# A change to a kernel

A Trainium2 kernel in raw Bass for eight cores. Each change is traced through the code before it is run; then its result is given, and at the end why.

## The inputs

From the reference program:

~~~python
kernel_name = 'mk_sandwich_d1_jaxref_1024_9f56c7'
def setup_inputs(seed: int = 0):
    np.random.seed(seed)
    _w = jnp.asarray
    def _L0_attn_setup():
        import jax, jax.numpy as jnp
        import numpy as np
        EPS = 1e-06
        def _phi(x):
            return jax.nn.elu(x) + 1.0
        key = jax.random.key(seed)
        k1, k2, k3, k4, k5 = jax.random.split(key, 5)
        B, S, H, Dh = (4, 4096, 16, 64)
        E = H * Dh
        query = jax.random.normal(k1, (B, S, E), dtype=jnp.float32)
        scale = 1.0 / np.sqrt(Dh)
        Wq = jax.random.normal(k2, (H, Dh, Dh), dtype=jnp.float32) * scale
        Wk = jax.random.normal(k3, (H, Dh, Dh), dtype=jnp.float32) * scale
        Wv = jax.random.normal(k4, (H, Dh, Dh), dtype=jnp.float32) * scale
        Wo = jax.random.normal(k5, (E, E), dtype=jnp.float32) * (1.0 / np.sqrt(E))
        return {'query': query, 'Wq': Wq, 'Wk': Wk, 'Wv': Wv, 'Wo': Wo}
    _L0_attn_in = _L0_attn_setup()
    def _L0_ffn_setup():
        import jax, jax.numpy as jnp
        import numpy as np
        D_MODEL = 1024
        key = jax.random.key(seed)
        k_x, k_w, k_a1, k_a2 = jax.random.split(key, 4)
        x = jax.random.normal(k_x, (4, 2048, D_MODEL), dtype=jnp.float32)
        weight = jax.random.normal(k_w, (D_MODEL, D_MODEL), dtype=jnp.float32) * 0.02
        aux_weight1 = jax.random.normal(k_a1, (D_MODEL, D_MODEL), dtype=jnp.float32) * 0.02
        aux_weight2 = jax.random.normal(k_a2, (D_MODEL, D_MODEL), dtype=jnp.float32) * 0.02
        bias = jnp.zeros((D_MODEL,), dtype=jnp.float32)
        return {'x': x, 'weight': weight, 'aux_weight1': aux_weight1, 'aux_weight2': aux_weight2, 'bias': bias}
    _L0_ffn_in = _L0_ffn_setup()
    _d = {
        "L0_attn_query": _L0_attn_in["query"],
        "L0_attn_Wq": _L0_attn_in["Wq"],
        "L0_attn_Wk": _L0_attn_in["Wk"],
        "L0_attn_Wv": _L0_attn_in["Wv"],
        "L0_attn_Wo": _L0_attn_in["Wo"],
        "L0_ffn_weight": _L0_ffn_in["weight"],
        "L0_ffn_aux_weight1": _L0_ffn_in["aux_weight1"],
        "L0_ffn_aux_weight2": _L0_ffn_in["aux_weight2"],
        "L0_ffn_bias": _L0_ffn_in["bias"],
    }
    _x0 = _d["L0_attn_query"]
    _d["L0_attn_query"] = jax.random.normal(jax.random.fold_in(jax.random.key(seed), 1), (16, 2048, 1024), dtype=_x0.dtype)
    del _x0
    return _d
~~~

## The kernel

This version passes the check below.

~~~python
import numpy as np
import concourse.bass as bass
import concourse.mybir as mybir
from concourse.bass_utils import run_bass_kernel_spmd
from contextlib import ExitStack
F32 = mybir.dt.float32
BF16 = mybir.dt.bfloat16
AF = mybir.ActivationFunctionType
ALU = mybir.AluOpType
D = 1024
NCH = 8
NCORES = 8
SEQ_PER_CORE = 2
SEQLEN = 2048
NT = SEQLEN // 128
NG = SEQ_PER_CORE * NT
ROWS = SEQ_PER_CORE * SEQLEN
EPS_LN = 1e-5
EPS_ATTN = 1e-6
ALPHA = 0.125
XNW = 132
GW = 74
B0 = 24
SLOTS = B0 + NG + 3
FIRST_Q = 8
FIRST_P = 16
NSTAGE = 2 * NCH
def k_tile(T):
    if 0 <= T < B0 + 4:
        return T
    return T - 4 if B0 + 8 <= T < B0 + 12 else None
def q_at(T):
    if 5 <= T < 17:
        return T - 5
    return T - 16 if 28 <= T < 48 else None
def den_at(T):
    s = T - B0
    if T == 17:
        return 0
    if s == 13:
        return 4
    return s // 4 + 1 if s >= 0 and s % 4 == 0 and s <= 24 and s != 12 else None
def b_tile(T):
    return T - B0 if B0 <= T < B0 + NG else None
def build_nc():
    nc = bass.Bass("TRN2", target_bir_lowering=False)
    x_d = nc.dram_tensor("x", [ROWS, D], F32, kind="ExternalInput").ap()
    wq_d = nc.dram_tensor("wq", [128, D], F32, kind="ExternalInput").ap()
    wk_d = nc.dram_tensor("wk", [128, D], F32, kind="ExternalInput").ap()
    wv_d = nc.dram_tensor("wv", [128, D], F32, kind="ExternalInput").ap()
    wo_d = nc.dram_tensor("wo", [D, D], F32, kind="ExternalInput").ap()
    wt_d = nc.dram_tensor("wt", [D, D], F32, kind="ExternalInput").ap()
    a1_d = nc.dram_tensor("a1", [D, D], F32, kind="ExternalInput").ap()
    a2_d = nc.dram_tensor("a2", [D, D], F32, kind="ExternalInput").ap()
    bias_d = nc.dram_tensor("bias", [1, D], F32, kind="ExternalInput").ap()
    eye_d = nc.dram_tensor("eye", [128, 128], F32, kind="ExternalInput").ap()
    y_d = nc.dram_tensor("y", [ROWS, D], F32, kind="ExternalOutput").ap()
    rden_d = nc.dram_tensor("rden_scratch", [NG // 4, 16, 512], BF16).ap()
    A = nc.alloc_sbuf_tensor
    wq_b = A("wq_b", [128, D], BF16)
    wk_b = A("wk_b", [128, D], BF16)
    wv_b = A("wv_b", [128, D], BF16)
    eye_b = A("eye_b", [128, 128], BF16)
    xnt = A("xnt", [128, NCH * SEQLEN], BF16)
    big_wt = A("big_wt", [128, NCH * D], BF16)
    big_a1 = A("big_a1", [128, NCH * D], BF16)
    wo_b = A("wo_b", [128, NCH * D], BF16)
    big_aq = A("big_aq", [128, 2 * NCH * D], BF16)
    first = A("first", [128, 3 * 2 * D + 2 * NCH * XNW], BF16)
    a2_b = big_aq[:, 0:NCH * D]
    q_b = big_aq[:, NCH * D:2 * NCH * D]
    p_b = big_wt
    kv_b = [big_a1[:], first[:, 0:NCH * D]]
    late = big_aq.bitcast(F32)
    x1_b = [late[:, i * D:(i + 1) * D] for i in range(5)]
    t_b = [late[:, (5 + i) * D:(6 + i) * D] for i in range(2)]
    xn2_b = [big_aq[:, (14 + i) * D:(15 + i) * D] for i in range(2)]
    xn2t_b = [A(f"xn2t_b{i}", [128, D], BF16) for i in range(2)]
    xa_b = [first.bitcast(F32)[:, i * D:(i + 1) * D] for i in range(3)]
    xn_b = [first[:, 6 * D + i * NCH * XNW:6 * D + (i + 1) * NCH * XNW] for i in range(2)]
    xn_b.append(A("xn_b2", [128, NCH * XNW], BF16)[:])
    xb_b = [A(f"xb_b{i}", [128, D], F32) for i in range(3)]
    ex_b = [A(f"ex_b{i}", [128, D], BF16) for i in range(2)]
    exq_b = [A(f"exq_b{i}", [128, D], BF16) for i in range(2)]
    kf_b = [A(f"kf_b{i}", [128, D], BF16) for i in range(2)]
    qf_b = [A(f"qf_b{i}", [128, NCH * 512], BF16) for i in range(3)]
    rdbc_b = A("rdbc_b", [128, NCH * 512], BF16)
    junk_b = A("junk_b", [128, D], BF16)
    bias_b = xb_b[NSTAGE % 3]
    den_s = A("den_s", [16, 512], F32)
    den_r = A("den_r", [128, 64], F32)
    rden_r = A("rden_r", [128, 64], BF16)
    gblk_b = A("gblk_b", [128, NCH * 128], BF16)
    gt_b = A("gt_b", [128, NCH * 128], BF16)
    zblk_b = A("zblk_b", [128, NCH * 16], BF16)
    pw_s = A("pw_s", [128, 1], F32)
    epsa_s = A("epsa_s", [128, 1], F32)
    nm1_s = A("nm1_s", [128, NG], F32)
    bn_s = [A(f"bn_s{i}", [128, 12], F32) for i in range(2)]
    ag_s = [A(f"ag_s{i}", [128, 2], F32) for i in range(2)]
    sw_s = [A(f"sw_s{i}", [128, 1], F32) for i in range(2)]
    nw_s = [A(f"nw_s{i}", [128, 1], F32) for i in range(2)]
    ve_s = A("ve_s", [128, 4], F32)
    r1_s = [A(f"r1_s{i}", [128, 1], F32) for i in range(2)]
    ss_s = [A(f"ss_s{i}", [128, 4], F32) for i in range(2)]
    r2_s = [A(f"r2_s{i}", [128, 1], F32) for i in range(2)]
    r3_s = [A(f"r3_s{i}", [128, 1], F32) for i in range(2)]
    mb3_s = [A(f"mb3_s{i}", [128, 1], F32) for i in range(2)]
    nm4_s = [A(f"nm4_s{i}", [128, 1], F32) for i in range(2)]
    r4_s = [A(f"r4_s{i}", [128, 1], F32) for i in range(2)]
    mb4_s = [A(f"mb4_s{i}", [128, 1], F32) for i in range(2)]
    PS_K = nc.alloc_psum_tensor("PS_K", [128, D], F32)
    PS_G = nc.alloc_psum_tensor("PS_G", [128, D], F32)
    PS_A = nc.alloc_psum_tensor("PS_A", [128, D], F32)
    PS_H = nc.alloc_psum_tensor("PS_H", [128, D], F32)
    ps_t = [PS_A[:, i * 512:(i + 1) * 512].bitcast(BF16) for i in range(2)]
    ps_gt = [ps_t[0], PS_G[:, 0:512].bitcast(BF16)]
    ps_kv = [PS_A, PS_G]
    def ps_den(b):
        return (PS_A if b == 0 else PS_H)[0:16, 512:1024]
    xnt3 = xnt.rearrange("p (c n) -> p c n", c=NCH)
    def chunk(buf, c, n=128):
        return buf[:, c * n:(c + 1) * n]
    def rows(g):
        return slice(g * 128, (g + 1) * 128)
    with ExitStack() as st:
        def sem(name):
            return st.enter_context(nc.semaphore(name))
        s_xa = [sem(f"xa_loaded{i}") for i in range(3)]
        s_xb = [sem(f"xb_loaded{i}") for i in range(3)]
        s_out = [sem(f"out_stored{i}") for i in range(5)]
        s_w = {n: sem(f"loaded_{n}") for n in ("eye", "wk", "wq", "wv", "a1", "a2")}
        s_ta = [sem(f"xn_transposed{i}") for i in range(2)]
        s_t2 = [sem(f"xn2_transposed{i}") for i in range(2)]
        s_den = sem("den_spread")
        s_rden = sem("rden_stored")
        s_rdbc = sem("rden_broadcast")
        g_const = sem("pool_const")
        g_s = sem("pool_small")
        g_xn = sem("pool_xn")
        g_w = sem("pool_weight_centred")
        g_r2 = sem("pool_r2")
        g_xn2 = sem("pool_xn2")
        g_m4 = sem("pool_m4")
        g_r4 = sem("pool_r4")
        g_x1 = sem("pool_x1_shifted")
        v_const = sem("dve_const")
        v_bn = sem("dve_bn")
        v_ag = sem("dve_ag")
        v_kf = sem("dve_kf")
        v_gz = sem("dve_gz")
        v_q = sem("dve_q_piece")
        v_p = sem("dve_p_piece")
        v_kv = sem("dve_kv_half")
        v_qf = sem("dve_qf")
        v_rd = sem("dve_rden")
        v_q2 = sem("dve_qf_scaled")
        v_x1 = sem("dve_x1")
        v_y = sem("dve_y")
        a_xt = sem("act_xnt")
        a_sw = sem("act_weight_sums")
        a_rk = sem("act_relu_k")
        a_ex = sem("act_exp_k")
        a_rl = sem("act_relu_q")
        a_eq = sem("act_exp_q")
        a_gt = sem("act_gt")
        a_kvt = sem("act_kvt")
        a_kv = sem("act_kv_half")
        a_den = sem("act_den")
        a_s2 = sem("act_ss2")
        a_s3 = sem("act_ss3")
        a_t = sem("act_tanh")
        a_s4 = sem("act_ss4")
        p_t1 = sem("pe_t1")
        p_k = sem("pe_k")
        p_g = sem("pe_g")
        p_gt = sem("pe_gt")
        p_kvt = sem("pe_kvt")
        p_qp = sem("pe_q_piece")
        p_pp = sem("pe_p_piece")
        p_kv = sem("pe_kv_half")
        p_q = sem("pe_q")
        p_d = sem("pe_den")
        p_a = sem("pe_a")
        p_h = sem("pe_h")
        st.enter_context(nc.allow_low_precision(
            "deliberate bf16 matmul-operand casts; fp32 accumulation and elementwise math"))
        st.enter_context(nc.allow_non_contiguous_dma("broadcasts and small spreads"))
        block = st.enter_context(nc.Block())
        def xb_index(g):
            return NSTAGE + 1 + g
        def wait_xb(e, n):
            e.wait_ge(s_xb[n % 3], 16 * (n // 3 + 1))
        def wait_xa(e, g):
            e.wait_ge(s_xa[g % 3], 16 * (g // 3 + 1))
        @block.sync
        def _(e):
            def load_a(g):
                if g >= 3:
                    e.wait_ge(g_xn, g - 2)
                e.dma_start(out=xa_b[g % 3], in_=x_d[rows(g), :]).then_inc(s_xa[g % 3], 16)
            def stage(n):
                if n >= 3:
                    e.wait_ge(g_w, n - 2)
                src = wt_d if n < NCH else wo_d
                e.dma_start(out=xb_b[n % 3][:], in_=src[rows(n % NCH), :]).then_inc(s_xb[n % 3], 16)
            def load_bias():
                e.wait_ge(g_w, NSTAGE - 2)
                e.dma_start(out=bias_b[:], in_=bias_d.broadcast_to([128, D])
                            ).then_inc(s_xb[NSTAGE % 3], 16)
            def load_b(g):
                n = xb_index(g)
                if g < 2:
                    e.wait_ge(g_w, n - 2)
                elif g == 2:
                    e.wait_ge(v_p, NCH)
                else:
                    e.wait_ge(v_x1, g - 2)
                e.dma_start(out=xb_b[n % 3][:], in_=x_d[rows(g), :]).then_inc(s_xb[n % 3], 16)
            def turn_a(g):
                t = g % NT
                e.wait_ge(g_xn, g + 1)
                e.wait_ge(p_q, t // 4 * 4 + 4)
                e.wait_ge(p_k, t + 1 if t < 2 else g - 1)
                for c in range(NCH):
                    e.dma_start_transpose(
                        out=xnt[:, c * SEQLEN + t * 128:c * SEQLEN + (t + 1) * 128],
                        in_=xn_b[g % 3][:, c * XNW + 2:c * XNW + 130]).then_inc(s_ta[g % 2], 16)
            def turn2(g):
                j = g % 2
                e.wait_ge(g_xn2, g + 1)
                if g >= 2:
                    e.wait_ge(p_h, g - 1)
                e.dma_start_transpose(out=xn2t_b[j].rearrange("p (c n) -> p c n", c=NCH),
                                      in_=xn2_b[j]).then_inc(s_t2[j], 16)
            def spread(b):
                e.wait_ge(a_den, b + 1)
                if b:
                    e.wait_ge(v_rd, b)
                e.dma_start(out=den_r[:], in_=den_s.rearrange("h (a b) -> h a b", b=64)
                            ).then_inc(s_den, 16)
            def broadcast(b):
                e.wait_ge(v_rd, b + 1)
                e.dma_start(out=rden_d[b].rearrange("h (a b) -> (h a) b", b=64), in_=rden_r[:]
                            ).then_inc(s_rden, 16)
                e.wait_ge(s_rden, 16 * (b + 1))
                if b:
                    e.wait_ge(v_q2, 4 * b)
                src = rden_d[b].rearrange("(c two) n -> two c n", two=2)
                for k in range(2):
                    e.dma_start(
                        out=rdbc_b[64 * k:64 * (k + 1), :].rearrange("p (c n) -> p c n", c=NCH),
                        in_=src[k:k + 1].broadcast_to([64, NCH, 512])).then_inc(s_rdbc, 16)
            def store(g):
                e.wait_ge(v_y, g + 1)
                e.dma_start(out=y_d[rows(g), :], in_=x1_b[g % 5]).then_inc(s_out[g % 5], 16)
            for i in range(3):
                load_a(i)
                stage(i)
            for T in range(-1, SLOTS):
                s = T - B0
                if b_tile(T - 1) is not None:
                    turn2(s - 1)
                u = k_tile(T + 1)
                if u is not None:
                    if u >= NT:
                        turn_a(u)
                    if u + 3 < NG:
                        load_a(u + 3)
                if 3 <= T + 3 < NSTAGE:
                    stage(T + 3)
                if T == NSTAGE - 2:
                    load_bias()
                if T in (NSTAGE, NSTAGE + 1):
                    load_b(T - NSTAGE)
                if T == B0 - 1:
                    load_b(2)
                b = den_at(T - 1)
                if b is not None:
                    broadcast(b)
                if s >= 0 and s + 3 < NG:
                    load_b(s + 3)
                b = den_at(T)
                if b is not None:
                    spread(b)
                if b_tile(T - 3) is not None:
                    store(s - 3)
            for i in range(5):
                e.wait_ge(s_out[i], 16 * ((NG - i + 4) // 5))
        @block.gpsimd
        def _(e):
            n_small = [0]
            def small(inst):
                inst.then_inc(g_s, 1)
                n_small[0] += 1
            def settle():
                e.wait_ge(g_s, n_small[0])
            def load(name, dst, src):
                e.dma_start(out=dst, in_=src).then_inc(s_w[name], 16)
            def big(name, dst, src):
                load(name, dst.rearrange("p (c n) -> p c n", c=NCH),
                     src.rearrange("(c p) n -> p c n", p=128))
            def rstd(k, dst, var, scale):
                ve = ve_s[:, k:k + 1]
                small(e.tensor_scalar(ve, var, scale, float(EPS_LN), ALU.mult, ALU.add))
                settle()
                return e.tensor_tensor(dst, ve, pw_s[:], ALU.pow)
            def norm1(g):
                j = g % 2
                e.wait_ge(v_ag, g + 1)
                small(rstd(0, r1_s[j][:], ag_s[j][:, 1:2], 1.0))
                small(e.tensor_scalar(nm1_s[:, g:g + 1], ag_s[j][:, 0:1], -1.0, 0.0,
                                      ALU.mult, ALU.add))
                settle()
                wait_xa(e, g)
                if g >= 3:
                    e.wait_ge(p_g, g - 2)
                xo = xn_b[g % 3].rearrange("p (c n) -> p c n", n=XNW)
                e.tensor_scalar(xo[:, :, 2:130], xa_b[g % 3].rearrange("p (c n) -> p c n", n=128),
                                nm1_s[:, g:g + 1], r1_s[j][:], ALU.add, ALU.mult).then_inc(g_xn, 1)
            def centre(n):
                j = n % 2
                e.wait_ge(a_sw, n + 1)
                small(e.tensor_scalar(nw_s[j][:], sw_s[j][:], -1.0 / D, 0.0, ALU.mult, ALU.add))
                settle()
                wait_xb(e, n)
                dst = big_wt if n < NCH else wo_b
                e.tensor_scalar(chunk(dst, n % NCH, D), xb_b[n % 3][:], nw_s[j][:], 1.0,
                                ALU.add, ALU.mult).then_inc(g_w, 1)
            def mean4(g):
                j = g % 2
                e.wait_ge(a_t, g + 1)
                if g >= 2:
                    e.wait_ge(a_s4, g - 1)
                e.tensor_scalar(nm4_s[j][:], ss_s[j][:, 2:3], -1.0 / D, 0.0,
                                ALU.mult, ALU.add).then_inc(g_m4, 1)
            def rstd4(g):
                j = g % 2
                e.wait_ge(a_s4, g + 1)
                if g >= 2:
                    e.wait_ge(v_y, g - 1)
                rstd(3, r4_s[j][:], ss_s[j][:, 3:4], 1.0 / D).then_inc(g_r4, 1)
            def shift4(g):
                j = g % 2
                e.wait_ge(g_r4, g + 1)
                e.wait_ge(g_m4, g + 1)
                small(e.tensor_scalar(mb4_s[j][:], nm4_s[j][:], r4_s[j][:], 0.0,
                                      ALU.mult, ALU.add))
                settle()
                e.wait_ge(a_s3, g + 1)
                e.wait_ge(g_xn2, g + 1)
                e.tensor_scalar(x1_b[g % 5], x1_b[g % 5], mb4_s[j][:], 1.0,
                                ALU.add, ALU.mult).then_inc(g_x1, 1)
            def rstd2(g):
                j = g % 2
                e.wait_ge(a_s2, g + 1)
                if g >= 2:
                    e.wait_ge(v_x1, g - 1)
                if g:
                    e.wait_ge(g_r2, g)
                rstd(1, r2_s[j][:], ss_s[j][:, 0:1], 1.0 / D).then_inc(g_r2, 1)
            def norm3(g):
                j = g % 2
                e.wait_ge(a_s3, g + 1)
                small(rstd(2, r3_s[j][:], ss_s[j][:, 1:2], 1.0 / D))
                settle()
                small(e.tensor_scalar(mb3_s[j][:], nm1_s[:, g:g + 1], r3_s[j][:], float(ALPHA),
                                      ALU.mult, ALU.add))
                settle()
                if g >= 2:
                    e.wait_ge(s_t2[j], 16 * (g // 2))
                e.tensor_scalar(xn2_b[j], x1_b[g % 5], r3_s[j][:], mb3_s[j][:],
                                ALU.mult, ALU.add).then_inc(g_xn2, 1)
            load("eye", eye_b[:], eye_d)
            load("wk", wk_b[:], wk_d)
            e.memset(pw_s[:], -0.5).then_inc(g_const, 1)
            for i in range(3):
                xo = xn_b[i].rearrange("p (c n) -> p c n", n=XNW)
                e.memset(xo[:, :, 0:2], 1.0).then_inc(g_const, 1)
                e.memset(xo[:, :, 130:132], 1.0).then_inc(g_const, 1)
            big("a1", big_a1, a1_d)
            load("wq", wq_b[:], wq_d)
            load("wv", wv_b[:], wv_d)
            big("a2", a2_b, a2_d)
            e.wait_ge(g_const, 7)
            norm1(0)
            for T in range(SLOTS):
                s = T - B0
                if b_tile(T - 3) is not None:
                    mean4(s - 3)
                if k_tile(T + 1) is not None:
                    norm1(k_tile(T + 1))
                if T < NSTAGE:
                    centre(T)
                if b_tile(T - 3) is not None:
                    rstd4(s - 3)
                if b_tile(T) is not None:
                    rstd2(s)
                if b_tile(T - 3) is not None:
                    shift4(s - 3)
                if b_tile(T) is not None:
                    norm3(s)
        @block.tensor
        def _(e):
            def mm(out, lhsT, rhs, start, stop):
                return e.matmul(out, lhsT, rhs, start=start, stop=stop, skip_group_check=True)
            k_free = [None]
            def t1(g):
                e.wait_ge(g_xn, g + 1)
                if g >= 2:
                    e.wait_ge(a_xt, g - 1)
                for c in range(NCH):
                    i = e.transpose(chunk(ps_t[g % 2], c), xn_b[g % 3][:, c * XNW + 2:c * XNW + 130],
                                    eye_b[:])
                i.then_inc(p_t1, 1)
            def k_feat(g):
                t = g % NT
                if g < NT:
                    e.wait_ge(a_xt, g + 1)
                else:
                    e.wait_ge(s_ta[g % 2], 16 * NCH * (t // 2 + 1))
                if k_free[0]:
                    e.wait_ge(*k_free[0])
                for c in range(NCH):
                    i = mm(chunk(PS_K, c), xnt[:, c * SEQLEN + t * 128:c * SEQLEN + (t + 1) * 128],
                           chunk(wk_b, c), True, True)
                i.then_inc(p_k, 1)
                k_free[0] = (a_ex, g + 1)
            def gram(g):
                t = g % NT
                e.wait_ge(v_kf, g + 1)
                if g == NT:
                    e.wait_ge(v_gz, 1)
                for c in range(NCH):
                    for k in range(2):
                        lo = c * XNW + (1, 66)[k]
                        i = mm(PS_G[64 * k:64 * (k + 1), c * GW:c * GW + 65],
                               kf_b[g % 2][:, c * 128 + 64 * k:c * 128 + 64 * (k + 1)],
                               xn_b[g % 3][:, lo:lo + 65], t == 0 and c in (0, 7), t == NT - 1)
                i.then_inc(p_g, 1)
            def gram_t(seq):
                e.wait_ge(v_gz, seq + 1)
                if seq == 0:
                    e.wait_ge(a_xt, NT)
                for c in range(NCH):
                    i = e.transpose(chunk(ps_gt[seq], c), chunk(gblk_b, c), eye_b[:])
                i.then_inc(p_gt, 1)
            def kv_t(seq):
                e.wait_ge(a_gt, seq + 1)
                if seq == 0:
                    e.wait_ge(s_w["wv"], 16)
                    e.wait_ge(a_den, 1)
                for c in range(NCH):
                    i = mm(chunk(ps_kv[seq], c), chunk(wv_b, c), chunk(gt_b, c), True, True)
                i.then_inc(p_kvt, 1)
            def kv_piece(seq, c):
                e.wait_ge(a_kvt, seq + 1)
                if seq == 0 and c == 0:
                    e.wait_ge(g_w, NSTAGE)
                n = seq * NCH + c
                for h in range(2):
                    if c:
                        e.wait_ge((a_kv, v_kv)[h], n)
                    mm(ps_kv[seq][:, h * 512:(h + 1) * 512], chunk(gt_b, c),
                       chunk(wo_b, c, D)[:, h * 512:(h + 1) * 512], True, True).then_inc(p_kv, 1)
            def q_half(i, h):
                if h == 0:
                    if i == 0:
                        e.wait_ge(s_w["a1"], 16)
                        e.wait_ge(g_w, NCH)
                    else:
                        e.wait_ge(v_q, i)
                for k in range(NCH):
                    r = mm(PS_H[:, h * 512:(h + 1) * 512],
                           chunk(big_a1, k, D)[:, i * 128:(i + 1) * 128],
                           chunk(big_wt, k, D)[:, h * 512:(h + 1) * 512], k == 0, k == NCH - 1)
                if h:
                    r.then_inc(p_qp, 1)
            def p_half(i, h):
                if h == 0:
                    if i == 0:
                        e.wait_ge(s_w["a2"], 16)
                        e.wait_ge(v_q, NCH)
                    else:
                        e.wait_ge(v_p, i)
                for k in range(NCH):
                    r = mm(PS_H[:, h * 512:(h + 1) * 512],
                           chunk(q_b, k, D)[:, i * 128:(i + 1) * 128],
                           chunk(a2_b, k, D)[:, h * 512:(h + 1) * 512], k == 0, k == NCH - 1)
                if h:
                    r.then_inc(p_pp, 1)
            def q_step(i):
                b, p = i % NT // 4, i % 4
                if i < NT:
                    e.wait_ge(a_xt, 4 * b + 4)
                if i == 0:
                    e.wait_ge(s_w["wq"], 16)
                e.wait_ge(*k_free[0])
                for c2 in range(2):
                    c = 2 * p + c2
                    r = mm(chunk(PS_K, c2, 512), chunk(wq_b, c),
                           xnt[:, c * SEQLEN + b * 512:c * SEQLEN + (b + 1) * 512], True, True)
                r.then_inc(p_q, 1)
                k_free[0] = (a_eq, i + 1)
            def den(b, s):
                e.wait_ge(v_qf, 4 * b + 4)
                e.wait_ge(v_gz, b // 4 + 1)
                if b == 0:
                    e.wait_ge(a_xt, NT)
                elif s < 3:
                    e.wait_ge(v_p, NCH)
                else:
                    e.wait_ge(a_t, s - 2)
                for c in range(NCH):
                    r = mm(ps_den(b), chunk(zblk_b, c, 16), chunk(qf_b[b % 3], c, 512),
                           c == 0, c == NCH - 1)
                r.then_inc(p_d, 1)
            def attend(g):
                b, seq, t = g // 4, g // NT, g % NT
                e.wait_ge(v_q2, 4 * b + 4)
                if t == 0:
                    e.wait_ge(a_kv, NCH * (seq + 1))
                    e.wait_ge(v_kv, NCH * (seq + 1))
                if g:
                    e.wait_ge(v_x1, g)
                for h in range(2):
                    for c in range(NCH):
                        lo = c * 512 + t % 4 * 128
                        r = mm(PS_A[:, h * 512:(h + 1) * 512], qf_b[b % 3][:, lo:lo + 128],
                               chunk(kv_b[seq], c, D)[:, h * 512:(h + 1) * 512],
                               c == 0, c == NCH - 1)
                r.then_inc(p_a, 1)
            def ffn(g, b):
                e.wait_ge(s_t2[g % 2], 16 * (g // 2 + 1))
                if g:
                    e.wait_ge(a_t, g)
                else:
                    e.wait_ge(v_p, NCH)
                for h in range(2):
                    if h and b is not None:
                        e.wait_ge(a_den, b + 1)
                    for c in range(NCH):
                        r = mm(PS_H[:, h * 512:(h + 1) * 512], chunk(xn2t_b[g % 2], c),
                               chunk(p_b, c, D)[:, h * 512:(h + 1) * 512], c == 0, c == NCH - 1)
                r.then_inc(p_h, 1)
            e.wait_ge(s_w["eye"], 16)
            e.wait_ge(s_w["wk"], 16)
            for T in range(SLOTS):
                s = T - B0
                last, b, i = k_tile(T - 1), den_at(T), q_at(T)
                if T < B0:
                    if T < NT:
                        t1(T)
                    if FIRST_Q <= T < FIRST_Q + NCH:
                        q_half(T - FIRST_Q, 0)
                    if FIRST_P <= T < FIRST_P + NCH:
                        p_half(T - FIRST_P, 0)
                    if i is not None:
                        q_step(i)
                    if FIRST_Q <= T < FIRST_Q + NCH:
                        q_half(T - FIRST_Q, 1)
                    if last is not None:
                        gram(last)
                    if T == 17:
                        gram_t(0)
                        den(0, s)
                    if T == 18:
                        kv_t(0)
                    if 19 <= T < 23:
                        kv_piece(0, 2 * (T - 19))
                    if FIRST_P <= T < FIRST_P + NCH:
                        p_half(T - FIRST_P, 1)
                    if 19 <= T < 23:
                        kv_piece(0, 2 * (T - 19) + 1)
                else:
                    if b_tile(T) is not None:
                        attend(s)
                    if last is not None:
                        gram(last)
                    if i is not None:
                        q_step(i)
                    if b is not None:
                        den(b, s)
                    if s == 15:
                        for c in range(NCH // 2):
                            kv_piece(1, c)
                    if b_tile(T - 2) is not None:
                        ffn(s - 2, b)
                    if s == 13:
                        gram_t(1)
                    if s == 14:
                        kv_t(1)
                    if s == 15:
                        for c in range(NCH // 2, NCH):
                            kv_piece(1, c)
                if k_tile(T) is not None:
                    k_feat(k_tile(T))
        @block.vector
        def _(e):
            def stats1(g):
                j = g % 2
                wait_xa(e, g)
                if g >= 2:
                    e.wait_ge(g_xn, g - 1)
                e.bn_stats(bn_s[j][:, 0:6], xa_b[g % 3][:, 0:512])
                e.bn_stats(bn_s[j][:, 6:12], xa_b[g % 3][:, 512:1024]).then_inc(v_bn, 1)
                e.wait_ge(v_bn, g + 1)
                e.bn_aggr(ag_s[j][:], bn_s[j][:]).then_inc(v_ag, 1)
            def kf(g):
                j = g % 2
                e.wait_ge(a_ex, g + 1)
                e.wait_ge(a_rk, g + 1)
                e.scalar_tensor_tensor(kf_b[j][:], ex_b[j][:], 1.0, kf_b[j][:], ALU.min, ALU.add
                                       ).then_inc(v_kf, 1)
            def qf(i):
                e.wait_ge(a_eq, i + 1)
                e.wait_ge(a_rl, i + 1)
                dst = chunk(qf_b[i // 4 % 3], i % 4, D)
                e.scalar_tensor_tensor(dst, exq_b[i % 2][:], 1.0, dst, ALU.min, ALU.add
                                       ).then_inc(v_qf, 1)
            def gram_out(seq):
                e.wait_ge(p_g, (seq + 1) * NT)
                if seq:
                    e.wait_ge(p_gt, seq)
                    e.wait_ge(p_d, 4 * seq)
                e.tensor_copy(
                    bass.AP(gblk_b, 0, [[1024, 64], [128, NCH], [1, 64]]),
                    bass.AP(PS_G, 1, [[1024, 64], [GW, NCH], [1, 64]]))
                e.tensor_copy(
                    bass.AP(gblk_b, 64 * 1024 + 64, [[1024, 64], [128, NCH], [1, 64]]),
                    bass.AP(PS_G, 64 * 1024, [[1024, 64], [GW, NCH], [1, 64]]))
                e.tensor_copy(bass.AP(zblk_b, 0, [[128, 64], [18, NCH]]),
                              bass.AP(PS_G, 0, [[1024, 64], [GW, NCH]]))
                e.tensor_copy(bass.AP(zblk_b, 64 * 128 + 1, [[128, 64], [18, NCH]]),
                              bass.AP(PS_G, 64 * 1024 + 64, [[1024, 64], [GW, NCH]])
                              ).then_inc(v_gz, 1)
            def q_out(i):
                e.wait_ge(p_qp, i + 1)
                e.tensor_copy(chunk(q_b, i, D), PS_H[:]).then_inc(v_q, 1)
            def p_out(i):
                e.wait_ge(p_pp, i + 1)
                if i == 0:
                    wait_xb(e, NSTAGE)
                e.scalar_tensor_tensor(chunk(p_b, i, D), bias_b[:], 1.0 / (ALPHA * D), PS_H[:],
                                       ALU.mult, ALU.add).then_inc(v_p, 1)
            def kv_out(seq, c):
                e.wait_ge(p_kv, 2 * (seq * NCH + c) + 2)
                e.tensor_copy(chunk(kv_b[seq], c, D)[:, 512:1024], ps_kv[seq][:, 512:1024]
                              ).then_inc(v_kv, 1)
            def recip(b):
                e.wait_ge(s_den, 16 * (b + 1))
                if b:
                    e.wait_ge(s_rden, 16 * b)
                e.reciprocal(rden_r[:], den_r[:]).then_inc(v_rd, 1)
            def scale_q(b):
                e.wait_ge(s_rdbc, 32 * (b + 1))
                e.wait_ge(p_d, b + 1)
                for p in range(4):
                    e.tensor_tensor(chunk(qf_b[b % 3], p, D), chunk(qf_b[b % 3], p, D),
                                    chunk(rdbc_b, p, D), ALU.mult).then_inc(v_q2, 1)
            def resid(g):
                e.wait_ge(p_a, g + 1)
                wait_xb(e, xb_index(g))
                e.wait_ge(g_r2, g + 1)
                if g >= 5:
                    e.wait_ge(s_out[g % 5], 16 * (g // 5))
                e.scalar_tensor_tensor(x1_b[g % 5], PS_A[:], r2_s[g % 2][:],
                                       xb_b[xb_index(g) % 3][:], ALU.mult, ALU.add
                                       ).then_inc(v_x1, 1)
            def finish(g):
                e.wait_ge(g_x1, g + 1)
                e.wait_ge(g_r4, g + 1)
                e.scalar_tensor_tensor(x1_b[g % 5], t_b[g % 2], r4_s[g % 2][:], x1_b[g % 5],
                                       ALU.mult, ALU.add).then_inc(v_y, 1)
            e.memset(gblk_b[:], 0.0).then_inc(v_const, 1)
            e.memset(zblk_b[:], 0.0).then_inc(v_const, 1)
            e.memset(epsa_s[:], float(EPS_ATTN)).then_inc(v_const, 1)
            e.wait_ge(v_const, 3)
            stats1(0)
            for T in range(SLOTS):
                s = T - B0
                if k_tile(T + 1) is not None:
                    stats1(k_tile(T + 1))
                if k_tile(T - 1) is not None:
                    kf(k_tile(T - 1))
                if T == 17:
                    gram_out(0)
                if s == 13:
                    gram_out(1)
                b = den_at(T - 1)
                if b is not None:
                    recip(b)
                if T < B0 and q_at(T) is not None:
                    qf(q_at(T))
                if 19 <= T < 23:
                    kv_out(0, 2 * (T - 19))
                if FIRST_Q <= T < FIRST_Q + NCH:
                    q_out(T - FIRST_Q)
                if FIRST_P <= T < FIRST_P + NCH:
                    p_out(T - FIRST_P)
                if 19 <= T < 23:
                    kv_out(0, 2 * (T - 19) + 1)
                if b_tile(T) is not None:
                    resid(s)
                if T >= B0 and q_at(T) is not None:
                    qf(q_at(T))
                if s == 15:
                    for c in range(NCH // 2):
                        kv_out(1, c)
                if b_tile(T - 3) is not None:
                    finish(s - 3)
                if s == 15:
                    for c in range(NCH // 2, NCH):
                        kv_out(1, c)
                b = den_at(T - 2)
                if b is not None:
                    scale_q(b)
        @block.scalar
        def _(e):
            last_junk = [None]
            def junk():
                if last_junk[0]:
                    e.wait_ge(*last_junk[0])
                return junk_b[:]
            def cache(g):
                t = g % NT
                e.wait_ge(p_t1, g + 1)
                e.activation(xnt3[:, :, t * 128:(t + 1) * 128],
                             ps_t[g % 2].rearrange("p (c n) -> p c n", c=NCH),
                             AF.Copy).then_inc(a_xt, 1)
            def weight_sums(n):
                wait_xb(e, n)
                if n >= 2:
                    e.wait_ge(g_w, n - 1)
                e.activation(junk(), xb_b[n % 3][:], AF.Identity,
                             accum_out=sw_s[n % 2][:]).then_inc(a_sw, 1)
                last_junk[0] = (a_sw, n + 1)
            def phi_k(g):
                e.wait_ge(p_k, g + 1)
                if g >= 2:
                    e.wait_ge(p_g, g - 1)
                    e.wait_ge(v_kf, g - 1)
                e.activation(kf_b[g % 2][:], PS_K[:], AF.Relu).then_inc(a_rk, 1)
                e.activation(ex_b[g % 2][:], PS_K[:], AF.Exp).then_inc(a_ex, 1)
            def phi_q(i):
                b = i // 4
                e.wait_ge(p_q, i + 1)
                if b >= 3:
                    e.wait_ge(p_a, 4 * (b - 2))
                e.activation(chunk(qf_b[b % 3], i % 4, D), PS_K[:], AF.Relu).then_inc(a_rl, 1)
                if i >= 2:
                    e.wait_ge(v_qf, i - 1)
                e.activation(exq_b[i % 2][:], PS_K[:], AF.Exp).then_inc(a_eq, 1)
            def gram_t_out(seq):
                e.wait_ge(p_gt, seq + 1)
                if seq:
                    e.wait_ge(p_kv, 2 * NCH * seq)
                e.activation(gt_b[:], ps_gt[seq], AF.Copy).then_inc(a_gt, 1)
            def kv_t_out(seq):
                e.wait_ge(p_kvt, seq + 1)
                e.wait_ge(a_gt, seq + 1)
                e.activation(gt_b[:], ps_kv[seq][:], AF.Copy).then_inc(a_kvt, 1)
            def kv_out(seq, c):
                e.wait_ge(p_kv, 2 * (seq * NCH + c) + 1)
                if seq and c == 0:
                    e.wait_ge(p_g, NG)
                e.activation(chunk(kv_b[seq], c, D)[:, 0:512], ps_kv[seq][:, 0:512], AF.Copy
                             ).then_inc(a_kv, 1)
            def den_out(b):
                e.wait_ge(p_d, b + 1)
                if b:
                    e.wait_ge(s_den, 16 * b)
                e.activation(den_s[:], ps_den(b), AF.Identity, bias=epsa_s[0:16, :]
                             ).then_inc(a_den, 1)
            def tanh(g):
                j = g % 2
                e.wait_ge(p_h, g + 1)
                if g >= 2:
                    e.wait_ge(v_y, g - 1)
                    e.wait_ge(g_m4, g - 1)
                e.activation(t_b[j], PS_H[:], AF.Tanh, accum_out=ss_s[j][:, 2:3]).then_inc(a_t, 1)
            def square4(g):
                j = g % 2
                e.wait_ge(g_m4, g + 1)
                e.wait_ge(a_t, g + 1)
                if g >= 2:
                    e.wait_ge(g_r4, g - 1)
                e.activation(junk(), t_b[j], AF.Square, bias=nm4_s[j][:],
                             accum_out=ss_s[j][:, 3:4]).then_inc(a_s4, 1)
                last_junk[0] = (a_s4, g + 1)
            def square2(g):
                j = g % 2
                e.wait_ge(p_a, g + 1)
                if g >= 2:
                    e.wait_ge(g_r2, g - 1)
                e.activation(junk(), PS_A[:], AF.Square, accum_out=ss_s[j][:, 0:1]
                             ).then_inc(a_s2, 1)
                last_junk[0] = (a_s2, g + 1)
            def square3(g):
                j = g % 2
                e.wait_ge(v_x1, g + 1)
                if g >= 2:
                    e.wait_ge(g_xn2, g - 1)
                e.activation(junk(), x1_b[g % 5], AF.Square, bias=nm1_s[:, g:g + 1],
                             accum_out=ss_s[j][:, 1:2]).then_inc(a_s3, 1)
                last_junk[0] = (a_s3, g + 1)
            e.wait_ge(v_const, 3)
            for T in range(SLOTS):
                s = T - B0
                if b_tile(T - 3) is not None:
                    tanh(s - 3)
                if k_tile(T - 1) is not None:
                    phi_k(k_tile(T - 1))
                if T < NT:
                    cache(T)
                if b_tile(T - 3) is not None:
                    square4(s - 3)
                if b_tile(T) is not None:
                    square2(s)
                if q_at(T) is not None:
                    phi_q(q_at(T))
                if T < NSTAGE:
                    weight_sums(T)
                if T == 17:
                    gram_t_out(0)
                if T == 18:
                    kv_t_out(0)
                if 19 <= T < 23:
                    kv_out(0, 2 * (T - 19))
                    kv_out(0, 2 * (T - 19) + 1)
                if den_at(T) is not None:
                    den_out(den_at(T))
                if s == 15:
                    for c in range(NCH // 2):
                        kv_out(1, c)
                if b_tile(T) is not None:
                    square3(s)
                if s == 13:
                    gram_t_out(1)
                if s == 14:
                    kv_t_out(1)
                if s == 15:
                    for c in range(NCH // 2, NCH):
                        kv_out(1, c)
    return nc
def kernel(L0_attn_query, L0_attn_Wq, L0_attn_Wk, L0_attn_Wv, L0_attn_Wo,
           L0_ffn_weight, L0_ffn_aux_weight1, L0_ffn_aux_weight2, L0_ffn_bias):
    f32 = np.float32
    x = np.ascontiguousarray(np.asarray(L0_attn_query, dtype=f32))
    Wq = np.asarray(L0_attn_Wq, dtype=f32)
    Wk = np.asarray(L0_attn_Wk, dtype=f32)
    Wv = np.asarray(L0_attn_Wv, dtype=f32)
    wq = np.zeros((128, NCH, 128), dtype=f32)
    wk = np.zeros((128, NCH, 128), dtype=f32)
    wv = np.zeros((128, NCH, 128), dtype=f32)
    for c in range(NCH):
        for k in range(2):
            s = slice(64 * k, 64 * k + 64)
            wq[s, c, s] = Wq[2 * c + k]
            wk[s, c, s] = Wk[2 * c + k]
            wv[s, c, s] = Wv[2 * c + k]
    common = {
        "wq": wq.reshape(128, D),
        "wk": wk.reshape(128, D),
        "wv": wv.reshape(128, D),
        "wo": np.ascontiguousarray(np.asarray(L0_attn_Wo, dtype=f32)),
        "wt": np.ascontiguousarray(np.asarray(L0_ffn_weight, dtype=f32).T),
        "a1": np.ascontiguousarray(np.asarray(L0_ffn_aux_weight1, dtype=f32)),
        "a2": np.ascontiguousarray(np.asarray(L0_ffn_aux_weight2, dtype=f32)),
        "bias": np.ascontiguousarray(
            np.asarray(L0_ffn_bias, dtype=f32).reshape(1, D)),
        "eye": np.eye(128, dtype=f32),
    }
    B = x.shape[0]
    xr = x.reshape(B, SEQLEN, D)
    in_maps = []
    for c in range(NCORES):
        xc = np.ascontiguousarray(
            xr[c * SEQ_PER_CORE:(c + 1) * SEQ_PER_CORE].reshape(ROWS, D))
        in_maps.append({"x": xc, **common})
    nc = build_nc()
    res = run_bass_kernel_spmd(nc, in_maps, core_ids=list(range(NCORES)))
    out = np.empty((B, SEQLEN, D), dtype=np.float32)
    for c in range(NCORES):
        out[c * SEQ_PER_CORE:(c + 1) * SEQ_PER_CORE] = \
            res.results[c]["y"].reshape(SEQ_PER_CORE, SEQLEN, D)
    return out.reshape(x.shape)
~~~

## The check

Each version is built for the chip and then run in the instruction-level simulator with its race detector on. The run must end, and the outputs must be finite and agree with the reference within bounds. A version can fail by a data race, a semaphore race, a deadlock, NaN or inf, wrong values, a read of memory that it has not written, or a refusal by the build. The simulator fills memory that was never written with NaN and refuses most reads of bytes that still belong to an earlier tile.

## Change 1, to the kernel above

~~~diff
--- before.py
+++ after.py
@@ -18,8 +18,6 @@
 EPS_LN = 1e-5
 EPS_ATTN = 1e-6
 ALPHA = 0.125
-XNW = 132
-GW = 74
 B0 = 24
 SLOTS = B0 + NG + 3
 FIRST_Q = 8
@@ -30,8 +28,8 @@
         return T
     return T - 4 if B0 + 8 <= T < B0 + 12 else None
 def q_at(T):
-    if 5 <= T < 17:
-        return T - 5
+    if 11 <= T < 23:
+        return T - 11
     return T - 16 if 28 <= T < 48 else None
 def den_at(T):
     s = T - B0
@@ -66,7 +64,7 @@
     big_a1 = A("big_a1", [128, NCH * D], BF16)
     wo_b = A("wo_b", [128, NCH * D], BF16)
     big_aq = A("big_aq", [128, 2 * NCH * D], BF16)
-    first = A("first", [128, 3 * 2 * D + 2 * NCH * XNW], BF16)
+    first = A("first", [128, 8 * D], BF16)
     a2_b = big_aq[:, 0:NCH * D]
     q_b = big_aq[:, NCH * D:2 * NCH * D]
     p_b = big_wt
@@ -77,8 +75,7 @@
     xn2_b = [big_aq[:, (14 + i) * D:(15 + i) * D] for i in range(2)]
     xn2t_b = [A(f"xn2t_b{i}", [128, D], BF16) for i in range(2)]
     xa_b = [first.bitcast(F32)[:, i * D:(i + 1) * D] for i in range(3)]
-    xn_b = [first[:, 6 * D + i * NCH * XNW:6 * D + (i + 1) * NCH * XNW] for i in range(2)]
-    xn_b.append(A("xn_b2", [128, NCH * XNW], BF16)[:])
+    xn_b = [first[:, (6 + i) * D:(7 + i) * D] for i in range(2)] + [A("xn_b2", [128, D], BF16)[:]]
     xb_b = [A(f"xb_b{i}", [128, D], F32) for i in range(3)]
     ex_b = [A(f"ex_b{i}", [128, D], BF16) for i in range(2)]
     exq_b = [A(f"exq_b{i}", [128, D], BF16) for i in range(2)]
@@ -93,6 +90,7 @@
     gblk_b = A("gblk_b", [128, NCH * 128], BF16)
     gt_b = A("gt_b", [128, NCH * 128], BF16)
     zblk_b = A("zblk_b", [128, NCH * 16], BF16)
+    ones_b = A("ones_b", [128, 2], BF16)
     pw_s = A("pw_s", [128, 1], F32)
     epsa_s = A("epsa_s", [128, 1], F32)
     nm1_s = A("nm1_s", [128, NG], F32)
@@ -116,6 +114,8 @@
     ps_t = [PS_A[:, i * 512:(i + 1) * 512].bitcast(BF16) for i in range(2)]
     ps_gt = [ps_t[0], PS_G[:, 0:512].bitcast(BF16)]
     ps_kv = [PS_A, PS_G]
+    def ps_att(g):
+        return PS_G if g > NT and g % 2 else PS_A
     def ps_den(b):
         return (PS_A if b == 0 else PS_H)[0:16, 512:1024]
     xnt3 = xnt.rearrange("p (c n) -> p c n", c=NCH)
@@ -222,10 +222,8 @@
                 e.wait_ge(g_xn, g + 1)
                 e.wait_ge(p_q, t // 4 * 4 + 4)
                 e.wait_ge(p_k, t + 1 if t < 2 else g - 1)
-                for c in range(NCH):
-                    e.dma_start_transpose(
-                        out=xnt[:, c * SEQLEN + t * 128:c * SEQLEN + (t + 1) * 128],
-                        in_=xn_b[g % 3][:, c * XNW + 2:c * XNW + 130]).then_inc(s_ta[g % 2], 16)
+                e.dma_start_transpose(out=xnt3[:, :, t * 128:(t + 1) * 128], in_=xn_b[g % 3]
+                                      ).then_inc(s_ta[g % 2], 16)
             def turn2(g):
                 j = g % 2
                 e.wait_ge(g_xn2, g + 1)
@@ -315,9 +313,8 @@
                 wait_xa(e, g)
                 if g >= 3:
                     e.wait_ge(p_g, g - 2)
-                xo = xn_b[g % 3].rearrange("p (c n) -> p c n", n=XNW)
-                e.tensor_scalar(xo[:, :, 2:130], xa_b[g % 3].rearrange("p (c n) -> p c n", n=128),
-                                nm1_s[:, g:g + 1], r1_s[j][:], ALU.add, ALU.mult).then_inc(g_xn, 1)
+                e.tensor_scalar(xn_b[g % 3], xa_b[g % 3], nm1_s[:, g:g + 1], r1_s[j][:],
+                                ALU.add, ALU.mult).then_inc(g_xn, 1)
             def centre(n):
                 j = n % 2
                 e.wait_ge(a_sw, n + 1)
@@ -359,13 +356,14 @@
                 if g:
                     e.wait_ge(g_r2, g)
                 rstd(1, r2_s[j][:], ss_s[j][:, 0:1], 1.0 / D).then_inc(g_r2, 1)
-            def norm3(g):
+            def norm3(g, before):
                 j = g % 2
                 e.wait_ge(a_s3, g + 1)
                 small(rstd(2, r3_s[j][:], ss_s[j][:, 1:2], 1.0 / D))
                 settle()
                 small(e.tensor_scalar(mb3_s[j][:], nm1_s[:, g:g + 1], r3_s[j][:], float(ALPHA),
                                       ALU.mult, ALU.add))
+                before()
                 settle()
                 if g >= 2:
                     e.wait_ge(s_t2[j], 16 * (g // 2))
@@ -374,20 +372,17 @@
             load("eye", eye_b[:], eye_d)
             load("wk", wk_b[:], wk_d)
             e.memset(pw_s[:], -0.5).then_inc(g_const, 1)
-            for i in range(3):
-                xo = xn_b[i].rearrange("p (c n) -> p c n", n=XNW)
-                e.memset(xo[:, :, 0:2], 1.0).then_inc(g_const, 1)
-                e.memset(xo[:, :, 130:132], 1.0).then_inc(g_const, 1)
+            e.memset(ones_b[:], 1.0).then_inc(g_const, 1)
             big("a1", big_a1, a1_d)
             load("wq", wq_b[:], wq_d)
             load("wv", wv_b[:], wv_d)
             big("a2", a2_b, a2_d)
-            e.wait_ge(g_const, 7)
+            e.wait_ge(g_const, 2)
             norm1(0)
             for T in range(SLOTS):
                 s = T - B0
-                if b_tile(T - 3) is not None:
-                    mean4(s - 3)
+                if NG + 2 <= s < NG + 4:
+                    mean4(s - 2 - 1)
                 if k_tile(T + 1) is not None:
                     norm1(k_tile(T + 1))
                 if T < NSTAGE:
@@ -399,7 +394,7 @@
                 if b_tile(T - 3) is not None:
                     shift4(s - 3)
                 if b_tile(T) is not None:
-                    norm3(s)
+                    norm3(s, lambda: mean4(s - 2) if s >= 2 else None)
         @block.tensor
         def _(e):
             def mm(out, lhsT, rhs, start, stop):
@@ -410,15 +405,14 @@
                 if g >= 2:
                     e.wait_ge(a_xt, g - 1)
                 for c in range(NCH):
-                    i = e.transpose(chunk(ps_t[g % 2], c), xn_b[g % 3][:, c * XNW + 2:c * XNW + 130],
-                                    eye_b[:])
+                    i = e.transpose(chunk(ps_t[g % 2], c), chunk(xn_b[g % 3], c), eye_b[:])
                 i.then_inc(p_t1, 1)
             def k_feat(g):
                 t = g % NT
                 if g < NT:
                     e.wait_ge(a_xt, g + 1)
                 else:
-                    e.wait_ge(s_ta[g % 2], 16 * NCH * (t // 2 + 1))
+                    e.wait_ge(s_ta[g % 2], 16 * (t // 2 + 1))
                 if k_free[0]:
                     e.wait_ge(*k_free[0])
                 for c in range(NCH):
@@ -433,10 +427,12 @@
                     e.wait_ge(v_gz, 1)
                 for c in range(NCH):
                     for k in range(2):
-                        lo = c * XNW + (1, 66)[k]
-                        i = mm(PS_G[64 * k:64 * (k + 1), c * GW:c * GW + 65],
-                               kf_b[g % 2][:, c * 128 + 64 * k:c * 128 + 64 * (k + 1)],
-                               xn_b[g % 3][:, lo:lo + 65], t == 0 and c in (0, 7), t == NT - 1)
+                        hs = slice(c * 128 + 64 * k, c * 128 + 64 * (k + 1))
+                        mm(PS_G[64 * k:64 * (k + 1), c * 64:(c + 1) * 64], kf_b[g % 2][:, hs],
+                           xn_b[g % 3][:, hs], t == 0 and c == 0, t == NT - 1)
+                for c in range(NCH):
+                    i = mm(PS_G[:, 512 + c:513 + c], chunk(kf_b[g % 2], c), ones_b[:, 0:1],
+                           t == 0 and c == 0, t == NT - 1)
                 i.then_inc(p_g, 1)
             def gram_t(seq):
                 e.wait_ge(v_gz, seq + 1)
@@ -521,12 +517,14 @@
                 if t == 0:
                     e.wait_ge(a_kv, NCH * (seq + 1))
                     e.wait_ge(v_kv, NCH * (seq + 1))
-                if g:
+                if g > NT + 1:
+                    e.wait_ge(v_x1, g - 1)
+                elif g:
                     e.wait_ge(v_x1, g)
                 for h in range(2):
                     for c in range(NCH):
                         lo = c * 512 + t % 4 * 128
-                        r = mm(PS_A[:, h * 512:(h + 1) * 512], qf_b[b % 3][:, lo:lo + 128],
+                        r = mm(ps_att(g)[:, h * 512:(h + 1) * 512], qf_b[b % 3][:, lo:lo + 128],
                                chunk(kv_b[seq], c, D)[:, h * 512:(h + 1) * 512],
                                c == 0, c == NCH - 1)
                 r.then_inc(p_a, 1)
@@ -623,17 +621,13 @@
                 if seq:
                     e.wait_ge(p_gt, seq)
                     e.wait_ge(p_d, 4 * seq)
-                e.tensor_copy(
-                    bass.AP(gblk_b, 0, [[1024, 64], [128, NCH], [1, 64]]),
-                    bass.AP(PS_G, 1, [[1024, 64], [GW, NCH], [1, 64]]))
-                e.tensor_copy(
-                    bass.AP(gblk_b, 64 * 1024 + 64, [[1024, 64], [128, NCH], [1, 64]]),
-                    bass.AP(PS_G, 64 * 1024, [[1024, 64], [GW, NCH], [1, 64]]))
-                e.tensor_copy(bass.AP(zblk_b, 0, [[128, 64], [18, NCH]]),
-                              bass.AP(PS_G, 0, [[1024, 64], [GW, NCH]]))
-                e.tensor_copy(bass.AP(zblk_b, 64 * 128 + 1, [[128, 64], [18, NCH]]),
-                              bass.AP(PS_G, 64 * 1024 + 64, [[1024, 64], [GW, NCH]])
-                              ).then_inc(v_gz, 1)
+                for k in range(2):
+                    e.tensor_copy(
+                        bass.AP(gblk_b, 64 * k * 1025, [[1024, 64], [128, NCH], [1, 64]]),
+                        bass.AP(PS_G, 64 * k * 1024, [[1024, 64], [64, NCH], [1, 64]]))
+                    i = e.tensor_copy(bass.AP(zblk_b, 64 * k * 128 + k, [[128, 64], [18, NCH]]),
+                                      bass.AP(PS_G, 64 * k * 1024 + 512, [[1024, 64], [1, NCH]]))
+                i.then_inc(v_gz, 1)
             def q_out(i):
                 e.wait_ge(p_qp, i + 1)
                 e.tensor_copy(chunk(q_b, i, D), PS_H[:]).then_inc(v_q, 1)
@@ -664,7 +658,7 @@
                 e.wait_ge(g_r2, g + 1)
                 if g >= 5:
                     e.wait_ge(s_out[g % 5], 16 * (g // 5))
-                e.scalar_tensor_tensor(x1_b[g % 5], PS_A[:], r2_s[g % 2][:],
+                e.scalar_tensor_tensor(x1_b[g % 5], ps_att(g)[:], r2_s[g % 2][:],
                                        xb_b[xb_index(g) % 3][:], ALU.mult, ALU.add
                                        ).then_inc(v_x1, 1)
             def finish(g):
@@ -793,7 +787,7 @@
                 e.wait_ge(p_a, g + 1)
                 if g >= 2:
                     e.wait_ge(g_r2, g - 1)
-                e.activation(junk(), PS_A[:], AF.Square, accum_out=ss_s[j][:, 0:1]
+                e.activation(junk(), ps_att(g)[:], AF.Square, accum_out=ss_s[j][:, 0:1]
                              ).then_inc(a_s2, 1)
                 last_junk[0] = (a_s2, g + 1)
             def square3(g):
~~~

### Trace

1. Hunks in order.
- `XNW` and `GW` are removed.
- `q_at` moves from slots 5–16 to 11–22 for i=0..11 (PS_K, qf_b, p_q, a_eq, v_qf).
- `first` shrinks to 8*D; `xn_b` becomes three plain [128, D] buffers; `ones_b` is new.
- `ps_att(g)` puts odd g above 16 in PS_G.
- `turn_a` issues one transpose into `xnt3[:, :, ...]`, so s_ta gains 16 per tile rather than 128.
- `norm1` writes flat.
- `norm3(g, before)` calls `mean4` inside it; the old per-slot `mean4(s - 3)` becomes a tail `if NG + 2 <= s < NG + 4`.
- g_const falls from 7 to 2.
- `t1`, `k_feat` and `gram` take the new layout; key sums go to PS_G column 512+c.
- `attend`, `resid` and `square2` use `ps_att`.
- `gram_out` has new access patterns.

2. `q_at`. Does anything need q earlier than its new slot? `den(0)` at T=17 waits v_qf>=4; i=3 is now at T=14. `turn_a(16)` is issued at T=15 and waits p_q>=4, reached at T=14. `turn_a(20)` at T=19 needs 8, reached by i=7 at T=18. `turn_a(24)` at T=23 needs 12, reached by i=11 at T=22. `den(2)` at T=28 needs v_qf 12. PS_K handoff: at T=11 `q_step(0)` waits (a_ex, 11), raised by `phi_k(10)`, which Scalar issues earlier in the same slot; `k_feat(11)` then waits (a_eq, 1). Each producer sits at or before its consumer's slot, with no cycle.

3. xn layout. xa uses elements 0..6143 of `first`, xn_b[0] 6144..7167, xn_b[1] 7168..8191; the total is 8192. kv_b[1] covers all of it and is written at s=15. `gram(31)` runs at s=12, and `gram_out(1)` waits p_g>=32 before the chain that produces p_kv. Readers of xn are finished by then.

4. `turn_a`. The output is [128, 8, 128] and the input [128, 1024], the same mapping as `turn2`: out[p,c,n] = in[n, 128c+p]. Only the chunk step changes, to 2048. `k_feat` waits 16*(t//2+1), one transpose per tile per parity: t=0 needs 16, t=2 needs 32, t=15 needs 128. Could g+2 add to the count before g's wait has passed? `turn_a(g+2)` waits p_k>=g+1, which `k_feat(g)` raises after that wait. Both transpose users are on the SP queue, so a single stream is kept. The Trainium skill does not say whether a strided three-dimensional destination is accepted.

5. `gram` in PSUM. Head products fill columns 0..511, exactly bank 0; key sums fill 512..519 in bank 1. At t=0, c=0 the start for k=0 clears quadrants 0–1 of bank 0, k=1 clears quadrants 2–3, and the first ones-product clears bank 1 on all four. Chunks c=1..7 then find clear bits and overwrite. The Trainium skill's PSUM page gives this rule: a first matmul clears the bits of the bank on the quadrants written, and a later one overwrites where they are clear. The ones-product sums kf over 128 tokens for both heads, which is the required key sum.

6. `ones_b`. Pool's memset raises g_const, Pool waits for 2, then `norm1(0)` raises g_xn, which PE's `t1(0)` awaits before any gram. It is written before it is read. Two memsets carry increments: `pw_s` and `ones_b`. The count 2 agrees.

7. `gram_out`. 64*1025 = 65600 = 64*1024+64, the old offset. The zblk destination for k=1 is 64*128+1, as before; the source is column 512+c with step 1. The last of the four copies raises v_gz, so one increment per sequence remains.

8. `ps_att`. g=16 uses PS_A, 17 PS_G, 18 PS_A. `attend(17)` waits v_x1>=17; PE already waited a_kv>=16 and v_kv>=16 at g=16, so PS_G is evacuated. `attend(18)` waits v_x1>=17, meaning `resid(16)` read PS_A; `resid` waits g_r2, itself behind a_s2, so `square2(16)` is done too. `attend(31)` waits v_x1>=30, `resid(29)`, the last PS_G user. No bank is shared while busy.

9. `mean4` in the middle. Does `mean4(s-2)` inside `norm3(s)` wait on something behind it? It needs a_t>=s-1, from `tanh(s-2)` at Scalar slot s+1, one slot ahead of Pool. That needs p_h from `ffn(s-2)` at PE slot s, fed by xn2(s-2), already written. Scalar's slot s needs `resid(s)`, fed by `rstd2(s)`, which precedes `norm3(s)` on Pool; DVE's `finish(s-3)` needs `shift4(s-3)`, also earlier on Pool. No cycle at s=2, 15 or 31. The lambda is called at once, so its `s` is current.

10. `mean4` at the tail. Which tiles get a call? `b_tile(T)` holds for s=0..31, so `norm3` gives mean4(0) at s=2 through mean4(29) at s=31. The tail condition is `34 <= s < 36` with `mean4(s - 2 - 1)`. SLOTS = 24+32+3 = 59, so T ends at 58 and s at 34. Only s=34 qualifies: mean4(31). No slot calls mean4(30); s=32 and s=33 both fail the condition.

11. Consequence. After s=31, g_m4 stands at 30. At s=33 Scalar runs `tanh(30)`, whose waits are p_h>=31, v_y>=29 and g_m4>=29, all met. Then `square4(30)` executes `e.wait_ge(g_m4, g + 1)`, i.e. 31. On Pool at s=33, `rstd4(30)` executes `e.wait_ge(a_s4, g + 1)`, i.e. 31, which only `square4(30)` can raise. The sole remaining g_m4 increment, mean4(31) at s=34, lies behind `rstd4(30)` on Pool's queue, and also needs a_t>=32 from `tanh(31)`, behind `square4(30)` on Scalar. Scalar waits for Pool and Pool for Scalar.

12. Spread of the stall. `finish(30)` waits g_x1>=31, `store(30)` waits v_y>=31, and SP's final s_out waits never complete. Nothing else increments g_m4 or a_s4, so no schedule escapes.

13. Weighing. The layout, PSUM, attend and q-slot changes each close on a printed wait or count. The skipped mean4(30) is certain on every schedule and is met near the end of the run, at s=33. No earlier race or illegal operand was found; the residual doubt is the strided transpose at build time. The forecast is a hang between Scalar's `square4(30)` and Pool's `rstd4(30)`.

Verdict before the run: it deadlocks (chance of passing: 2 in 100).

### Result

The version deadlocked.

~~~text
DeadlockException: Deadlock detected!
simulate(): machine quiescent with 5 timeline(s) still parked — deadlock:
  Core 0: PL waits for ACT, ACT waits for PL.
  Core 0: PL is stuck at I-1796 (EventSemaphore, just before kernel.py:303): act_ss4 (Sem159) is 30 and must be >= 31. ACT I-6633 (Activation, kernel.py:782) would add 1, but comes 4 instructions after I-6629, where ACT is stuck; 1 more instruction would add to it.
  Core 0: ACT is stuck at I-6629 (EventSemaphore, just after kernel.py:775): pool_m4 (Sem130) is 30 and must be >= 31. PL I-1810 (TensorScalarPtr, kernel.py:332) would add 1, but comes 14 instructions after I-1796, where PL is stuck.
  Core 0: SP is stuck at I-490 (EventSemaphore, just before kernel.py:254): dve_y (Sem145) is 30 and must be >= 31. DVE I-5640 (TensorScalarPtr, kernel.py:667) would add 1, but comes 2 instructions after I-5638, where DVE is stuck; 1 more instruction would add to it.
  Core 0: PE is stuck at I-6651 (EventSemaphore, just after kernel.py:401): barrier_Pool_Activation_PE_DVE_SP_release (Sem97) is 0 and must be >= 1. PL I-6658 (EventSemaphore) would add 4, but comes 30 instructions after I-1796, where PL is stuck.
  Core 0: DVE is stuck at I-5638 (EventSemaphore, just before kernel.py:667): pool_x1_shifted (Sem132) is 30 and must be >= 31. PL I-1807 (TensorScalarPtr, kernel.py:349) would add 1, but comes 11 instructions after I-1796, where PL is stuck; 1 more instruction would add to it.
~~~

## Trying a fix

Steps 10 and 11 found this fault: `pool_m4` at 30 below 31 is the missing `mean4(30)`, and `act_ss4` at 30 is `rstd4(30)` waiting for `square4(30)`. The tail bounds must admit s=33 and s=34, both ahead of their `rstd4`.

~~~diff
--- before.py
+++ after.py
@@ -382,5 +382,5 @@
             for T in range(SLOTS):
                 s = T - B0
-                if NG + 2 <= s < NG + 4:
+                if NG + 1 <= s < NG + 3:
                     mean4(s - 2 - 1)
                 if k_tile(T + 1) is not None:
~~~

The tail now gives `mean4(30)` at s=33 and `mean4(31)` at s=34, so g_m4 reaches 32 and each `square4` can run before its `rstd4`. `mean4(30)` needs a_t 31 from `tanh(30)`, whose waits are p_h 31, v_y 29 and g_m4 29, all met. The reused `nm4_s` slots are guarded by a_s4 29 and 30. The remaining risk is wrong values, hidden by the stall, from the strided transpose or the new column layout of `PS_G`. Chance of passing: 92 in 100.

The patched version passed the check.

The run confirms that the two bounds end the stall and that the outputs agree with the reference; the patched version was not run on a chip. The patch cures the fault: it issues the missing `mean4(30)` and adds no wait beyond the two inside that call. It gives up nothing of the change, since `mean4` stays inside `norm3` for tiles 0 to 29.

## Why change 1 failed

A wait can end only if every increment it counts is issued and none of them stands behind a wait that needs it. That follows from the code and the message. Before the change, `mean4(s - 3)` and `rstd4(s - 3)` shared the guard `b_tile(T - 3) is not None`, so no tile could lose one alone. A chip would hang too (not run): the Trainium skill's page on debugging hangs lists unsatisfiable semaphore waits as a cause.

The trace in hindsight. The forecast before the run was right. Steps 10 and 11 decided it, and both hold: the tail's one qualifying slot, then the two opposed waits. Step 12's chain is in the message as well.

Step 13 left a doubt about the strided transpose at build time. The failing version built and ran to s = 33, and the patched version keeps that line and passes with its values compared, so the build and the simulator accept it; its behaviour on a chip is not run.

To carry over. When a per-tile call is moved into another loop body with a different slot offset, list the tile indices that body and its tail produce up to the loop's last slot, and check that every tile occurs once and ahead of its consumer.
